# A change to a kernel

A Trainium2 kernel in raw Bass. Each change is traced through the code before it is run; then its result is given, and at the end why.

## The inputs

From the reference program:

~~~python
kernel_name = 'mk_recurrent_d2_jaxref_r8_fd8f37'
~~~

The reference program's inputs, by name, type and shape:

~~~text
L0_attn_x: float32 [4, 512, 512]
L0_attn_wq: float32 [512, 512]
L0_attn_wk: float32 [512, 128]
L0_attn_wv: float32 [512, 128]
L0_attn_wo: float32 [512, 512]
L0_ffn_W_gate: float32 [512, 8]
L0_ffn_b_gate: float32 [8]
L0_ffn_W_e: float32 [8, 512, 512]
L0_ffn_b_e: float32 [8, 512]
L1_attn_Lambda_ri: float32 [64, 2]
L1_attn_p_ri: float32 [64, 2]
L1_attn_q_ri: float32 [64, 2]
L1_attn_Vc_ri: float32 [64, 64, 2]
L1_attn_Ct_ri: float32 [1, 64, 2]
L1_attn_Bp: float32 [64, 1]
L1_attn_D: float32 [1]
L1_attn_log_step: float32 [1]
L1_ffn_weight: float32 [512, 512]
L1_ffn_weight_scale_inv: float32 [4, 4]
L1_ffn_bias: float32 [512]
~~~

## The kernel

This version passes the check below. Parts that the changes do not touch are left out, as marked.

~~~python
from contextlib import ExitStack
import numpy as np
import concourse.bass as bass
from concourse import mybir
from concourse.alu_op_type import AluOpType as ALU
ACT = mybir.ActivationFunctionType
AX = mybir.AxisListType
F32 = mybir.dt.float32
BF16 = mybir.dt.bfloat16
U32 = mybir.dt.uint32
F32R = mybir.dt.float32r
I32 = mybir.dt.int32
P = 128
NB, S, D = 4, 512, 512
KB = D // P
TPB = S // P
NT = NB * TPB
H, HD, KV = 32, 16, 8
R = H // KV
E, TOPK = 8, 2
NS = 64
MT = NT * TOPK + E - 1
MPB = -(-MT // NB)
# ... lines 24 to 26 left out
KVG = 2 * KV * HD + E
NQK = KB + 1
HALF = R // 2
# ... lines 30 to 40 stand in the diff
    token_tile = 0
    for kind in PLAN:
        units.append((kind, tile if kind == "x" else token_tile))
        tile, token_tile = tile + (kind == "x"), token_tile + (kind == "o")
    assert tile == MT
    work, at = {}, 0
    for b in range(NB):
        for h, counts in enumerate(QUARTERS[b]):
            for gap, n in enumerate(counts):
                work[b, h, gap] = [(*divmod(q, KB),) for q in range(at, at + n)]
                at += n
    assert at == KB * len(units)
# ... lines 53 to 69 stand in the diff
    gathered, stored, loaded = {}, {}, {}
    places = {m: (b * KV + h, slot) for (b, h, slot), tiles in TURNS.items() for m in tiles}
    for m in range(MT):
        g, slot = places[m - 2] if m > 1 else (0, 1)
        q = 2 * g + 1 if slot == 0 else 2 * (g + 1)
        loaded.setdefault(divmod(q, 2), []).append(m)
        q -= 2 if m > 3 else 1
        stored.setdefault(divmod(q, 2), []).append(m)
        gathered.setdefault((q // 2, 0) if q > 1 and q % 2 else (max(q // 2 - 1, 0), 2), []).append(m)
    return gathered, stored, loaded
GATHERED, STORED, LOADED = rows_plan()
# ... lines 81 to 87 stand in the diff
NFIRST = COLS["minus"][1]
def constants():
    c = np.zeros((P, NCONST), np.float32)
    def put(name, a):
        c[:, COLS[name][0]:COLS[name][1]] = np.asarray(a, np.float32).reshape(-1, COLS[name][1] - COLS[name][0])
    p = np.arange(P)
    put("ident", np.eye(P))
# ... lines 95 to 104 left out
    put("i128", P * np.arange(NT)[None, :])
    put("tile", np.arange(MT)[None, :])
    put("i128m", P * np.arange(MT + 1)[None, :])
    put("iota", (p % KB * 32 + p // KB)[None, :])
    put("tilenum", np.arange(TOPK * NT)[None, :] % NT)
    put("part", p)
# ... lines 111 to 116 stand in the diff
    return c, dft.astype(np.float32)
def due(n):
    return not isinstance(n, int) or n > 0
# ... lines 120 to 128 left out
    def one(self):
        self.k += 1
        return 1
    def count(self):
        n = self.base + self.k
        assert n > 0
        return n if self.loop is None else (self.loop - self.start) * self.per + n
# ... lines 136 to 145 left out
def build(nc, x_d, wq_d, wk_d, wv_d, wo_d, wg_d, bg_d, we_d, be_d, lam_d, p_d, q_d, vct_d, ct_d, bp_d, dd_d,
          step_d, wft_d, sc_d, bf_d, const_d, dft_d, out_d):
    ctx = ExitStack()
    with ctx:
# ... lines 150 to 155 left out
        def sems(name, n):
            return [sem(f"{name}{i}") for i in range(n)]
# ... lines 158 to 162 left out
        qk_d = nc.dram_tensor("turned_parts", [NB, 2, NQK * P, S], F32).ap()
# ... lines 164 to 168 left out
        def const(name):
            return cst[:, COLS[name][0]:COLS[name][1]]
        ident = const("ident")
# ... lines 172 to 182 left out
        kt = sb("kt", [P, 2, 2, S], F32R)
# ... lines 184 to 186 left out
        number_b = sb("number_b", [P, TOPK * NT], BF16)
        d_c = sb("d_c", [P, 1])[:, :]
        roots = sb("roots", [P, 2, KB])
        slots = sb("slots", [P, TOPK, NT], U32)
        slots_i = sb("slots_i", [P, MT], U32)
        eid_i = sb("eid_i", [1, MT], I32)
# ... lines 193 to 199 stand in the diff
        def take(shape, dt=F32, restart=None):
            if restart is not None:
                used[0] = restart
            n = int(np.prod(shape[1:]))
            words = n if dt in (F32, U32, I32) else (n + 1) // 2
            a = arena[:, used[0]:used[0] + words]
            used[0] += words
            assert used[0] <= NAR, used[0]
            if dt != F32:
                a = a.bitcast(dt)
            names = "abcdef"[:len(shape) - 1]
            if len(shape) > 2:
                a = a.rearrange(f"p ({' '.join(names)}) -> p {' '.join(names)}",
                                **{m: k for m, k in zip(names, shape[1:])})
            return a
        bank = [ps(f"bank{i}", [P, D])[:, :] for i in range(6)]
# ... lines 216 to 218 left out
        def parts(name, shape, space, word):
            return nc.alloc_sbuf_tensor_at(name, shape, F32R, offset=starts[space] + 4 * word)
        a_load, a_rest = sem("a_load"), sem("a_rest")
        a_ones, a_cast = sem("a_ones"), sem("a_cast")
        a_wq, a_w = sems("a_wq", 2), sem("a_w")
        a_x = sems("a_x", TPB)
        a_stat = sems("a_stat", 2)
        a_rstd = sems("a_rstd", 2)
        a_xn = sems("a_xn", 2)
        a_store = sems("a_store", TPB)
        a_tr = sems("a_tr", 2)
        a_xt = sems("a_xt", 2)
        a_xl = sems("a_xl", 2)
        a_high, a_low = sem("a_high"), sem("a_low")
        a_q = sems("a_q", 2)
        a_kvg = sems("a_kvg", 2)
        a_rope = sems("a_rope", 2)
        a_add = sems("a_add", 2)
        a_v = sem("a_v")
        a_qt, a_qh, a_ql = sem("a_qt"), sem("a_qh"), sem("a_ql")
        a_ps = sems("a_ps", 2)
        dve_steps, pool_steps = sem("dve_steps"), sem("pool_steps")
# ... lines 241 to 285 left out
        first, second = picks[:, 0], picks[:, 1]
# ... lines 287 to 322 left out
        def sp_a(e):
# ... lines 324 to 329 left out
            e.dma_start(wkvg[:, :, 0:KV * HD], wk_d.rearrange("(k p) n -> p k n", p=P)).then_inc(a_w, 16)
            e.dma_start(wkvg[:, :, KV * HD:2 * KV * HD], wv_d.rearrange("(k p) n -> p k n", p=P)).then_inc(a_w, 16)
            e.dma_start(wkvg[:, :, 2 * KV * HD:], wg_d.rearrange("(k p) n -> p k n", p=P)).then_inc(a_w, 16)
# ... lines 333 to 336 left out
            for part in range(3):
                e.dma_start(be_f[32 * part:32 * part + E, :], be_d).then_inc(be_load, 16)
# ... lines 339 to 343 left out
            for b in range(NB):
                for u in range(TPB):
                    store_and_load(b, u, b < NB - 1)
                    if u >= 2 and b > 0:
# ... lines 348 to 358 stand in the diff
                shape = [P, TPB, E, E]
                above, equal, rank = above_of, equal_of, rank_of
                if piece == 0:
# ... lines 362 to 370 left out
                if piece == 1:
                    e.wait_ge(dve_steps, st.count())
                    lower = const("lower").rearrange("p (e j) -> p e j", e=E).unsqueeze(1).to_broadcast(shape)
                    v.tensor_tensor(equal, equal, lower, ALU.mult).then_inc(dve_steps, st.one())
                    e.wait_ge(dve_steps, st.count())
                    v.tensor_tensor(above, above, equal, ALU.add).then_inc(dve_steps, st.one())
                if piece == 2:
                    e.wait_ge(dve_steps, st.count())
                    v.tensor_reduce(rank, above, AX.X, ALU.add).then_inc(dve_steps, st.one())
                if piece == 3:
# ... lines 381 to 385 left out
                    v.tensor_tensor(chosen_b[:, of_all, :], f, s, ALU.add).then_inc(r_chosen, 1)
# ... lines 387 to 398 left out
            def low(b, u):
# ... lines 400 to 402 left out
                v.tensor_tensor(xl[:, u % 2].rearrange("p k t -> p (k t)"), turned_x(b, u)[:, :],
                                xh[:, u % 2].rearrange("p k t -> p (k t)").bitcast(F32), ALU.subtract).then_inc(a_xl[u % 2], 1)
            def rotate(b, u, name, last=None):
# ... lines 406 to 408 left out
                for i, table in enumerate(("cos", "sin")):
                    o4 = rt[:, u % 2, i, off:off + w].rearrange("p (h c d) -> p h c d", h=heads, c=2)
                    tab = const(table)[:, u * 8:u * 8 + 8].unsqueeze(1).unsqueeze(1)
                    if last is not None and i == 1:
                        e.wait_ge(dve_steps, st.count())
                        v.tensor_tensor(o4, x4, tab.to_broadcast([P, heads, 2, 8]), ALU.mult).then_inc(last, 1)
                    else:
                        v.tensor_tensor(o4, x4, tab.to_broadcast([P, heads, 2, 8]), ALU.mult).then_inc(dve_steps, st.one())
            def gate_of(b, u):
                return v.tensor_tensor(logit[:, b * TPB + u, :], ps_kvg[u % 2][:, 2 * KV * HD:KVG], bgb, ALU.add)
            def rope(b, u):
                if due(at := 4 * (nth(b, u) - 1)):
                    e.wait_ge(a_add[u % 2], at)
                if (b, u) == LAST:
                    rotate(b, u, "k")
# ... lines 424 to 430 stand in the diff
                for n in side_jobs(b, u)[0]:
                    maxima(e, 0, 0, n)
                rotate(b, u, "k")
                if (b, u) == (1, 3):
                    e.wait_ge(s4_b, 1)
                    v.tensor_copy(right_b[:, 0], bank[5][:, 3 * P:3 * P + 2 * NS].rearrange("p (n c) -> p n c", c=2)).then_inc(s4_be, 1)
# ... lines 437 to 439 left out
            def turned_low(b, u):
                e.wait_ge(a_qh, b * TPB + u + 1)
                high, low = (qk_parts[:, u // 2, c, :, (u % 2) * P:(u % 2 + 1) * P] for c in (0, 1))
                v.tensor_tensor(low, qk_turned, high.bitcast(F32), ALU.subtract).then_inc(a_ql, 1)
# ... lines 444 to 446 left out
            def sequence(b, more):
                for u in range(TPB):
                    if u == 3:
                        turned_low(b, 0)
                    elif due(b):
# ... lines 452 to 458 stand in the diff
                    rope(b, u)
                    for n in side_jobs(b, u)[1]:
# ... lines 461 to 487 left out
            for n in (4, 5, 6):
                maxima(e, 0, 1, n)
# ... lines 490 to 499 stand in the diff
            for dst, src in ((lam_b, lam_d), (left_b[:, 0], ct_d.rearrange("o n c -> (o n) c")), (left_b[:, 1], q_d), (right_b[:, 1], p_d)):
                e.dma_start(dst, src.partition_broadcast(P)).then_inc(s4_load, 16)
# ... lines 502 to 505 left out
        def numerators(e, st, c):
# ... lines 507 to 514 left out
            v.tensor_tensor(num[:, c], num[:, c], num_t, ALU.add if c == 0 else ALU.subtract).then_inc(dve_steps, st.one())
            e.wait_ge(dve_steps, st.count())
        def dve_s4(e, st, b, h):
# ... lines 518 to 521 left out
            piece, h = divmod(at, 6)
# ... lines 523 to 530 left out
            if h == 0:
                if piece == 0:
                    e.wait_ge(s4_step, 1)
                v.tensor_copy(col[:, 0:4], tab[:, :, bass.ds(piece, 1)]).then_inc(dve_steps, st.one())
# ... lines 535 to 539 left out
                v.tensor_scalar(den_r, lam_r, col[:, 4:5], col[:, 0:1], ALU.mult, ALU.add).then_inc(dve_steps, st.one())
                v.tensor_scalar(den_a, lam_i, col[:, 3:4], None, ALU.mult).then_inc(dve_steps, st.one())
                v.tensor_scalar(den_i, lam_r, col[:, 5:6], col[:, 1:2], ALU.mult, ALU.add).then_inc(dve_steps, st.one())
# ... lines 543 to 557 left out
            for c, x, y, op in ((0, n_r, n_i, ALU.add), (1, n_i, n_r, ALU.subtract)):
# ... lines 559 to 561 left out
                if h == 3 + 2 * c:
                    tt(big[2], big[0], big[1], op)
                    v.tensor_reduce(part_sum[:, c], big[2], AX.X, ALU.add).then_inc(dve_steps, st.one())
# ... lines 565 to 612 left out
        def dve_tap_parts(e):
            e.wait_ge(s4_parts, 1)
            nc.vector.tensor_copy(tap_parts, bank[5]).then_inc(s4_taken, 1)
        def dve_taps(e, st):
# ... lines 617 to 619 left out
            v.tensor_copy(taps[:, P:P + D], bank[5]).then_inc(dve_steps, st.one())
            e.wait_ge(dve_steps, st.count())
            v.tensor_tensor(taps[:, P:P + 1], taps[:, P:P + 1], d_c, ALU.add).then_inc(s4_row, 1)
        def pe_s4(e):
            t = nc.tensor
            e.wait_ge(s4_bw, 1)
            t.matmul(bank[5][:, 3 * P:3 * P + 2 * NS], bp_w[0:NS, :], vct[0:NS].rearrange("p n c -> p (n c)"), start=True, stop=True).then_inc(s4_b, 1)
        def pe_taps(e, c):
# ... lines 628 to 636 left out
            if c == 1:
                e.wait_ge(s4_taken, 1)
                t.matmul(bank[5], const("sel")[:, 0:1].to_broadcast([P, P]), tap_parts, start=True, stop=True).then_inc(s4_taps, 1)
# ... lines 640 to 644 left out
        BIAS = [(0, "round"), (1, "round"), (2, "round"), (1, "rest"), (2, "rest"), (1, "round"), (2, "round"), (2, "rest"), (2, "round")]
        def bias_part(e, n):
            part, step = BIAS[n]
            rows = slice(32 * part, 32 * part + E)
# ... lines 649 to 651 left out
            if step == "round":
                nc.gpsimd.tensor_copy(be3[rows, :], be_f[rows, :]).then_inc(m_be, 1)
            else:
                nc.gpsimd.tensor_tensor(be_f[rows, :], be_f[rows, :], be3[rows, :], ALU.subtract).then_inc(m_be, 1)
            e.wait_ge(m_be, n + 1)
        def pool_a(e, st):
            g = nc.gpsimd
            e.wait_ge(a_load, 16)
            def inverse_root(b, u):
                e.wait_ge(a_stat[u % 2], nth(b, u))
                g.tensor_tensor(rstd[:, u, :], mv[:, u, 1:2], const("eps"), ALU.add).then_inc(pool_steps, st.one())
                g.tensor_tensor(shift[:, u, :], mv[:, u, 0:1], const("minus"), ALU.mult).then_inc(pool_steps, st.one())
                e.wait_ge(pool_steps, st.count())
                g.tensor_tensor(rstd[:, u, :], rstd[:, u, :], const("half"), ALU.pow).then_inc(pool_steps, st.one())
                e.wait_ge(pool_steps, st.count())
                g.tensor_tensor(shift[:, u, :], shift[:, u, :], rstd[:, u, :], ALU.mult).then_inc(a_rstd[u % 2], 1)
# ... lines 668 to 676 stand in the diff
                g.memset(vb[:, :, :, HD + 1:], 0.0).then_inc(b_init, 1)
                e.wait_ge(b_init, 4)
            def add(b, u):
# ... lines 680 to 708 left out
        def act_a(e):
# ... lines 710 to 727 left out
            def value_columns(b, u):
                e.wait_ge(a_rope[u % 2], nth(b, u))
                nc.scalar.copy(v_tok[:, b, u, :], ps_kvg[u % 2][:, KV * HD:2 * KV * HD]).then_inc(a_v, 1)
# ... lines 731 to 741 left out
            def sequence(b, more):
                for u in range(TPB):
# ... lines 744 to 760 left out
                    if (b, u) == (1, 0):
                        e.wait_ge(a_rest, 32)
                        nc.scalar.copy(tri_b[:, :], const("tri")).then_inc(a_cast, 1)
                        nc.scalar.copy(number_b[:, :], const("tilenum")).then_inc(a_cast, 1)
                    if (b, u) == (1, 1):
                        e.wait_ge(s4_load, 128)
                        nc.scalar.activation(bp_w[0:NS, :], ident[0:NS, :], ACT.Identity, bias=bp_c[0:NS, :], scale=0.0).then_inc(s4_bw, 1)
                        nc.scalar.activation(inv_step, log_step, ACT.Exp, scale=-1.0).then_inc(s4_step, 1)
                    if (b, u) == (1, 2):
                        nc.scalar.copy(sel_e[:, :, :], const("sel").unsqueeze(2).to_broadcast([P, E, P])).then_inc(a_cast, 1)
# ... lines 771 to 786 left out
            for n in range(4):
                exps(e, 0, 0, n)
            turned_high(NB - 1, 2)
            for n in range(4, 8):
                exps(e, 0, 0, n)
# ... lines 792 to 798 stand in the diff
        def pe_a(e):
            t = nc.tensor
            e.wait_ge(a_ones, 1)
            keep_awake(18, bank[7])
# ... lines 803 to 873 left out
            values(e, 0, 0, ORDER[0])
            scores(e, (8,), (0, 1), (), None)
            values(e, 0, 0, ORDER[1])
            scores(e, (9,), (0, 1), (), None)
            e.wait_ge(b_e, NJ)
            keep_awake(9, bank[2])
# ... lines 880 to 886 stand in the diff
            def tt(out, a, b, op):
                v.tensor_tensor(out, a, b, op).then_inc(dve_steps, st.one())
                e.wait_ge(dve_steps, st.count())
            def total(out, a):
                v.tensor_reduce(out, a, AX.X, ALU.add).then_inc(dve_steps, st.one())
# ... lines 892 to 898 left out
            lower = compared[:, 0:E * E].rearrange("p (e j) -> p e j", e=E)
            tt(lower, tiles_of.unsqueeze(1).to_broadcast([P, E, E]), const("lower").rearrange("p (e j) -> p e j", e=E), ALU.mult)
            total(end_b, lower)
            v.tensor_tensor(end_a, end_b, tiles_of, ALU.add).then_inc(dve_steps, st.one())
            v.scalar_tensor_tensor(out=pos, in0=end_b.unsqueeze(1).to_broadcast([P, NT, E]), scalar=float(P), in1=ahead,
                                   op0=ALU.mult, op1=ALU.add).then_inc(dve_steps, st.one())
# ... lines 905 to 907 left out
            v.tensor_copy(slots[:, :, :], slot_f).then_inc(dve_steps, st.one())
            e.wait_ge(dve_steps, st.count())
            v.tensor_scalar(slot_r, slots[:, :, :], P - 1, None, ALU.bitwise_and).then_inc(dve_steps, st.one())
# ... lines 911 to 914 left out
        def dve_tiles(e, st):
# ... lines 916 to 918 left out
            v.tensor_tensor(of_tile[:, :, 0, :], slot_q.rearrange("p k n -> p (k n)").unsqueeze(2).to_broadcast(shape),
                            const("i128m")[:, 0:MT].unsqueeze(1).to_broadcast(shape), ALU.is_equal).then_inc(dve_steps, st.one())
# ... lines 921 to 924 left out
            v.tensor_scalar(of_tile[:, :, 0, :], of_tile[:, :, 0, :], const("part"), None, ALU.mult).then_inc(r_tile, 1)
        def dve_places(e):
            shape = [P, ON_DVE, P]
            nc.vector.tensor_tensor(of_place[:, 0:ON_DVE], slot_p.rearrange("p k n -> p (k n)")[:, 0:ON_DVE].unsqueeze(2).to_broadcast(shape),
                                    const("iota").unsqueeze(1).to_broadcast(shape), ALU.is_equal).then_inc(r_place, 1)
# ... lines 930 to 937 left out
        def dve_tokens(e, st):
            v = nc.vector
            e.wait_ge(r_back, 1)
            v.tensor_scalar(eid_f, of_slot[:, MT:2 * MT], float(P), None, ALU.mult).then_inc(dve_steps, st.one())
            e.wait_ge(dve_steps, st.count())
            v.tensor_tensor(eid_f, eid_f, of_slot[:, 0:MT], ALU.add).then_inc(r_tokens, 1)
# ... lines 944 to 947 left out
        def dve_experts(e, st):
# ... lines 949 to 954 left out
            v.tensor_reduce(eid_f, cmp, AX.X, ALU.add).then_inc(dve_steps, st.one())
            e.wait_ge(dve_steps, st.count())
            v.tensor_scalar(eid_f, eid_f, float(E - 1), None, ALU.min).then_inc(dve_steps, st.one())
# ... lines 958 to 980 left out
        qt = parts("qt", [P, 2, 2, HALF, S], "arena", 0)
        take([P, 2, 2, HALF, S], restart=0)
        pt = take([P, 2, len(BLOCKS), HALF, P], restart=4352)
        vb = take([P, TPB, KV, VW])
        NG = KV
        QB = S // 32
        oe = take([P, QB, VW])
        o2 = take([P, QB, 2 * HD])
        PAIRS = NG // 2
        ot = take([P, PAIRS + 1, TPB, P])
        OT_END = used[0]
        xr = [s_tok[:, NB - 1, u] for u in (1, 2, 3)]
        xg = [take([P, D])]
# ... lines 994 to 1002 stand in the diff
        left_b = take([P, 2, NS, 2])
        right_b = take([P, 2, NS, 2])
# ... lines 1005 to 1012 left out
        sums = take([P, 2, KB, 4])
        hx = take([P, 6, KB, 2])
# ... lines 1015 to 1021 stand in the diff
        b_s1, b_m, b_mx = sem("b_s1"), sem("b_m"), sem("b_mx")
        b_s2, b_e, b_sel, b_pv = sem("b_s2"), sem("b_e"), sem("b_sel"), sem("b_pv")
        b_o, b_on, b_o2 = sem("b_o"), sem("b_on"), sem("b_o2")
        b_p, b_s = sem("b_p"), sem("b_s")
        m_xt, m_y, m_ye = sem("m_xt"), sem("m_y"), sem("m_ye")
        m_x, m_xs, m_xl, m_st = sems("m_x", 3), sems("m_xs", 3), sems("m_xl", 2), sems("m_st", 2)
# ... lines 1028 to 1033 stand in the diff
        S1_BANK = (bank[0], bank[1], bank[5])
        S2_BANK = (bank[2], bank[3], bank[6])
        PROJECT_BANK = (7, 1, 6, 3)
        m_be = sem("m_be")
        def nth_of(per, b, h, k):
            return b * (NG * per) + (h * per + k)
        def next_group(b, h, n):
            return b + (h + n) // NG, (h + n) % NG
# ... lines 1042 to 1045 left out
        def load_first(e):
            e.wait_ge(b_init, 4)
            for half in range(2):
                e.wait_ge(a_ps[half], 16)
            q_rows = qk_d[0][:, 0:R * HD, :].rearrange("c (s i r) t -> c s i (r t)", s=2, r=HALF)
            k_rows = qk_d[0][:, D:D + 2 * HD, :].rearrange("c (g i) t -> c i g t", g=2)
            for s in range(2):
                for piece, (of_q, of_k) in enumerate(((0, 0), (0, 1), (1, 0))):
# ... lines 1054 to 1064 stand in the diff
                    e.wait_ge(a_xn[par], NT // 2)
            if not due(b) and h == 2:
                for u in (2, 3):
# ... lines 1068 to 1086 stand in the diff
                if due(at := nth_of(4, b, 0, 0)):
                    e.wait_ge(b_pv, at)
                e.wait_ge(a_v, (b + 1) * TPB)
                alone(e)
                g.tensor_copy(vb[:, :, :, 0:HD], v_tok[:, b].rearrange("p t (h d) -> p t h d", h=KV)).then_inc(b_v, 1)
            def select(b, h, j):
                e.wait_ge(b_e, nth_of(NJ, b, h, SELECT_AFTER[j]))
                alone(e)
                diag = pt[:, :, BLOCKS.index((j, j))]
                g.affine_select(out=diag, in_=diag, compare_op=ALU.is_ge, fill=0.0, base=0,
                                pattern=[[0, 2], [0, HALF], [1, P]], channel_multiplier=-1).then_inc(b_sel, 1)
# ... lines 1098 to 1119 left out
            def next_gather(b, h, slot):
                for m in GATHERED.get((b * NG + h, slot), ()):
                    gather(m)
            values(0)
            for b in range(NB):
                go(b)
# ... lines 1126 to 1136 stand in the diff
            scores_in = s1_bank(b, h, n)
            at, heads = 0, (0, 1) if kind == 4 else (kind % 2,) * 2
            queries = QUERIES_OF[kind]
            for r, q in zip(heads, queries):
                w = P * (q + 1)
                part = scores_in[:, at:at + w]
                i = v.tensor_tensor_reduce(out=part, in0=part, in1=const("mask")[:, S - w:], scale=1.0, scalar=LOWEST, op0=ALU.add, op1=ALU.max,
# ... lines 1144 to 1165 stand in the diff
                e.wait_ge(b_pv, nth_of(4, b, h, 4))
                if due(at := nth_of(1, b, h, 0)):
                    e.wait_ge(b_on, at)
                v.transpose(oe.rearrange("p q c -> p (q c)"), bank[4]).then_inc(b_o, 1)
            def normalise(b, h):
                e.wait_ge(b_o, nth_of(1, b, h, 1))
                v.reciprocal(rsum, oe[:, :, HD]).then_inc(dve_steps, st.one())
# ... lines 1173 to 1177 left out
            def pair_rows(b, i):
                e.wait_ge(b_on, nth_of(1, b, 2 * i, 2))
# ... lines 1180 to 1195 left out
            def go(b):
                for h in range(1 if b == 0 else 0, NG):
# ... lines 1198 to 1219 stand in the diff
                    if (b, h) == (NB - 1, NG - 1):
                        dve_tap_parts(e)
# ... lines 1222 to 1235 left out
        def projected(e, b, u, from_bank=7):
            e.wait_ge(b_p, b * TPB + (u + 1))
            nc.scalar.copy(s_tok[:, b, u, :], bank[from_bank]).then_inc(b_s, 1)
        def exps(e, b, h, n):
            s, i = n % 2, n // 2
            e.wait_ge(b_s2, nth_of(NJ, b, h, n + 1))
            if due(at := nth_of(4, b, h, VALUES_OF[i] - 4)):
                e.wait_ge(b_pv, at)
            first, second = (BLOCKS.index(block) for block in PAIRED[i])
            nc.scalar.activation(pt[:, s, first:second + 1:second - first].rearrange("p c r q -> p c (r q)"),
                         s2_bank(b, h, n).rearrange("p (c x) -> p c x", c=2), ACT.Exp, scale=HD ** -0.5).then_inc(b_e, 1)
        def act_b(e):
            a = nc.scalar
            def expert_y(m):
# ... lines 1250 to 1252 left out
                a.activation(yo[:, m % 2, :], bank[7], ACT.Relu).then_inc(m_ye, 1)
            def results(b, h, *gaps):
                for kind, n in ended(b, h, *gaps):
                    if kind == "x":
                        expert_y(n)
                    else:
# ... lines 1259 to 1278 stand in the diff
                    for half in range(2):
                        e.wait_ge(a_ps[half], 16 * NB)
            for u in range(2):
                gate(e, 0, u)
        def scores(e, of_first, g1, of_second, g2):
            for n in range(max(len(of_first), len(of_second))):
                if g1 is not None and n < len(of_first):
                    scores_1(e, *g1, of_first[n])
                if g2 is not None and n < len(of_second):
# ... lines 1288 to 1302 stand in the diff
                e.wait_ge(b_m, at)
            stack = qt_first if alone_in_bank else qt[:, h // 2 % 2, h % 2]
            rows = slice(64 * s, 64 * s + ROWS)
            r, queries = None if kind == 4 else kind % 2, QUERIES_OF[kind]
            at = 0
            for x, q in enumerate(queries):
# ... lines 1309 to 1313 left out
        def scores_2(e, b, h, n):
            t = nc.tensor
            s, i = n % 2, n // 2
            if n == 0:
                e.wait_ge(b_mr, nth_of(32, b, h, 32))
            if (b, h) == (0, 1) and n == 0:
                e.wait_ge(a_ql, NT)
                e.wait_ge(b_e, NJ)
# ... lines 1322 to 1324 left out
            rows = slice(64 * s, 64 * s + ROWS + 2)
            pair = PAIRED[i]
            queries = qt[rows, h // 2 % 2, h % 2].rearrange("p r (t q) -> p t r q", q=P)
            def keys(j):
                return kt[rows, h // 2 % 2, h % 2, j * P:(j + 1) * P]
            if pair[0][0] == pair[1][0]:
                j, q = pair[0]
                i = t.matmul(to, keys(j), queries[:, q:q + 2], start=True, stop=True)
            else:
                for x, (j, q) in enumerate(pair):
                    i = t.matmul(to[:, x * HALF * P:(x + 1) * HALF * P], keys(j), queries[:, q],
                                 start=(x == 0), stop=True, skip_group_check=True)
            i.then_inc(b_s2, 1)
# ... lines 1338 to 1349 stand in the diff
                    e.wait_ge(b_v, b + 1)
            e.wait_ge(b_e, nth_of(NJ, b, h, VALUES_AFTER[j]))
            e.wait_ge(b_sel, nth_of(4, b, h, ORDER.index(j) + 1))
            at = BLOCKS.index((j, j))
            for r in range(R):
                i = nc.tensor.matmul(bank[4][VW * r:VW * (r + 1), j * P:], vb[:, j, h, :], pt[:, r // HALF, at:at + TPB - j, r % HALF, :],
                             start=(j == ORDER[0]), stop=(j == ORDER[-1]), skip_group_check=True)
            i.then_inc(b_pv, 1)
        def pe_b(e):
# ... lines 1359 to 1361 left out
            def bank_free(n):
                if n > 0:
                    kind, done = UNITS[n - 1]
                    e.wait_ge(m_ye if kind == "x" else b_s, done + 1)
            def expert(m, k):
                if k == 0:
                    if m == 0:
                        e.wait_ge(r_slot_rows, 1)
                        e.wait_ge(r_eid, 1)
                        e.wait_ge(e_load, 16 * KB * E)
# ... lines 1372 to 1380 left out
            def project(b, u, k, to=7):
                if u == 0 and k == 0:
                    e.wait_ge(b_wo, 16 * 2 * R)
# ... lines 1384 to 1387 left out
            def quarters(b, h, gap):
                for n, k in WORK[b, h, gap]:
                    kind, at = UNITS[n]
                    if k == 0:
                        bank_free(n)
                    if kind == "x":
                        expert(at, k)
                    else:
                        project(at // TPB, at % TPB, k)
            ex = {}
            def go(b):
# ... lines 1399 to 1417 stand in the diff
                    for u, k in taken[first:end]:
                        if (u, k) == (0, 0):
                            e.wait_ge(m_ye, MT)
                        if (u, k) == (1, 0):
                            e.wait_ge(b_me, NB * NG)
                        if (u, k) == (2, 0):
                            e.wait_ge(b_e, NB * NG * NJ)
                        project(b, u, k, PROJECT_BANK[u])
                e.wait_ge(b_m, NB * NG * NJ)
# ... lines 1427 to 1447 left out
        def sp_b(e):
# ... lines 1449 to 1459 left out
            def stores(b, h, *gaps):
                for kind, m in ended(b, h, *gaps):
                    if kind == "x":
                        e.wait_ge(m_ye, m + 1)
                        e.dma_start(y_t[m], yo[:, m % 2, :]).then_inc(m_st[m % 2], 16)
            def go(b):
                for h in range(NG):
# ... lines 1467 to 1477 stand in the diff
                    if (b, h) in WEIGHTS:
                        out_weights(WEIGHTS.index((b, h)))
# ... lines 1480 to 1492 left out
            def out_weights(r):
                for g in range(2):
                    at = VW * r + HD * g
                    e.dma_start(wo[at:at + HD], wo_d.rearrange("(k g r d) n -> g r d k n", g=2, r=R, d=HD)[g, r]).then_inc(b_wo, 16)
            for s in range(2):
                maximum_rows(e, 0, 0, s)
            for par in range(2):
# ... lines 1500 to 1506 stand in the diff
        c_y = w_e[:, 2:4].rearrange("p e (t k) d -> p (e t) k d", k=TOPK)
        dft = [v_tok.rearrange("p b u n -> p (b u n)").rearrange("p (k n) -> p k n", k=KB), s_tok[:, NB - 1]]
        c_xn = w_e[:, 6, 0:2]
        c_g, c_o = c_g_o[:, 0:2], c_g_o[:, 2:4]
        c_xh = parts("c_xh", [P, 2, KB, P], "arena", 0)
        c_xl = parts("c_xl", [P, 2, KB, P], "arena", 2 * D)
# ... lines 1513 to 1525 left out
        c_lo = sems("c_lo", 2)
        c_ld, c_ga = sems("c_ld", TPB), sems("c_ga", TPB)
        c_gate, c_x1, c_stat, c_root, c_r, c_n = (sems(n, 2) for n in ("c_gate", "c_x1", "c_stat", "c_root", "c_r", "c_n"))
        c_tr, c_te, c_lin, c_conv, c_pre, c_sil, c_prod, c_done = (
            sems(n, 2) for n in ("c_tr", "c_te", "c_lin", "c_conv", "c_pre", "c_sil", "c_prod", "c_done"))
        c_out = sems("c_out", TPB)
        def gate(e, b, u):
            e.wait_ge(c_ga[u], b * 32 + 32)
            nc.scalar.activation(c_y[:, u, 1, :], c_y[:, u, 0, :], ACT.Silu, scale=1.0 / TOPK).then_inc(c_gate[u % 2], 1)
        def sp_c(e):
            e.wait_ge(m_y, MT)
# ... lines 1537 to 1562 left out
        def rows(e, b, u):
            if not due(b) and not due(u):
                e.wait_ge(m_y, MT)
                for par in range(2):
                    e.wait_ge(m_st[par], 16 * ((MT + 1 - par) // 2))
# ... lines 1568 to 1852 left out
~~~

## The check

Each version is built for the chip and then run in the instruction-level simulator with its race detector on. The run must end, and the outputs must be finite and agree with the reference within bounds. A version can fail by a data race, a semaphore race, a deadlock, NaN or inf, wrong values, a read of memory that it has not written, or a refusal by the build. The simulator fills memory that was never written with NaN and refuses most reads of bytes that still belong to an earlier tile.

## Change 1, to the kernel above

~~~diff
--- before.py
+++ after.py
@@ -30,11 +30,11 @@
 BLOCKS = [(j, t) for j in range(TPB) for t in range(j, TPB)]
 PAIRED = [((0, 0), (0, 1)), ((0, 2), (0, 3)), ((2, 2), (2, 3)), ((1, 1), (3, 3)), ((1, 2), (1, 3))]
 ORDER = [0, 2, 3, 1]
-GAPS = 5
+GAPS = 4
 PLAN = "x" * 12 + ("ooxoo" + "x" * 9) * 2 + "ooxoo" + "x" * 6
-SIX, EIGHT = (2, 1, 1, 1, 1), (2, 2, 1, 1, 2)
+SIX, MIDDLE, FRONT = (2, 2, 2, 0), (2, 4, 2, 0), (4, 2, 2, 0)
 NONE = (0,) * GAPS
-SIZES = [NONE, (0, 0, 0, 2, 2)] + [SIX, EIGHT] * 12 + [SIX, SIX] + [SIX, EIGHT, (2, 2, 1, 1, 0), NONE]
+SIZES = [NONE, (0, 0, 2, 2)] + [SIX, MIDDLE, SIX, FRONT] * 6 + [SIX, SIX] + [SIX, MIDDLE, SIX, NONE]
 QUARTERS = [SIZES[KV * b:KV * (b + 1)] for b in range(NB)]
 def schedule():
     units, tile = [], 0
@@ -53,17 +53,17 @@
     return units, work
 UNITS, WORK = schedule()
 def times_of(k):
-    return {UNITS[n][1]: 4 * (b * KV + h) + min(gap, 3) for (b, h, gap), quarters in WORK.items() for n, q in quarters
+    return {UNITS[n][1]: GAPS * (b * KV + h) + gap for (b, h, gap), quarters in WORK.items() for n, q in quarters
             if q == k and UNITS[n][0] == "x"}
 def ended(b, h, *gaps):
     return [UNITS[n] for gap in gaps for n, k in WORK[b, h, gap] if k == KB - 1]
 def turns():
     first, last, at = times_of(0), times_of(KB - 1), {}
     for m in range(MT):
-        t = first[m] - 2 + m if m < 2 else max(first[m] - 2, last[m - 2])
-        t += -1 if t % 2 == 0 and (m < 2 or t > last[m - 2]) else t % 2 == 0
-        assert t < first[m]
-        at.setdefault((t // (4 * KV), t // 4 % KV, t % 4 // 2), []).append(m)
+        free = last[m - 2] if m > 1 else GAPS
+        slots = [t for t in range(free, first[m]) if t % GAPS in (1, 2)]
+        t = max([t for t in slots if t < first[m] - 1] or slots)
+        at.setdefault((t // (GAPS * KV), t // GAPS % KV, t % GAPS - 1), []).append(m)
     return at
 TURNS = turns()
 def rows_plan():
@@ -81,7 +81,7 @@
 COLS = {}
 _at = 0
 for _name, _n in (("ident", P), ("half", 1), ("eps", 1), ("minus", 1), ("mask", S), ("tri", P), ("cos", TPB * 8), ("sin", TPB * 8), ("s4", 16),
-                  ("lower", E * E), ("i128", NT), ("i128m", MT + 1), ("tile", MT), ("iota", P), ("tilenum", TOPK * NT), ("part", 1), ("sel", E)):
+                  ("lower", E * E), ("i128", NT), ("i128m", MT + 1), ("tile", MT), ("iota", P), ("tilenum", TOPK * NT), ("part", 1), ("sel", E), ("less", 1)):
     COLS[_name] = (_at, _at + _n)
     _at += _n
 NCONST = _at
@@ -111,6 +111,7 @@
     put("half", -0.5)
     put("eps", EPS)
     put("minus", -1.0)
+    put("less", -1.0 * (p // 8 % 8 == 1))
     put("sel", np.arange(E)[None, :] == p[:, None] % 32)
     ang = 2 * np.pi * ((np.arange(D)[:, None] * np.arange(D)[None, :]) % D) / D
     dft = np.stack([np.cos(ang), -np.sin(ang)]) / D
@@ -193,7 +194,7 @@
         be3 = sb("be3", [P, D], BF16)
         sel_e = sb("sel_e", [P, E, P], BF16)
         inv_step = sb("inv_step", [P, 1])[:, :]
-        NAR = 18440
+        NAR = 18640
         starts["arena"] = aligned(nc.sbuf_base)
         arena = sb("arena", [P, NAR])
         used = [0]
@@ -348,11 +349,13 @@
                         store_parts(e, b - 1, u - 2)
                     if (b, u) == (NB - 2, 0):
                         load_first(e)
-            load_stacks(e, 0, 0)
+            for h in (0, 1):
+                load_stack(e, 0, h)
         def dve_a(e, st):
             v = nc.vector
             v.memset(ones_b[:, :], 1.0).then_inc(a_ones, 1)
             v.memset(be3[:, :], 0.0).then_inc(dve_steps, st.one())
+            v.memset(m_cols, 0.0).then_inc(dve_steps, st.one())
             e.wait_ge(a_load, 16)
             def ranks(b, piece):
                 of_all = slice(b * TPB, (b + 1) * TPB)
@@ -424,7 +427,7 @@
                     gate_of(b, u).then_inc(dve_steps, st.one())
                     for piece in range(TPB):
                         ranks(b, piece)
-                    maxima_rows(e, 0, 0)
+                    maxima_rows(e, st, 0, 0)
                     rotate(b, u, "q", a_rope[u % 2])
                     return
                 rotate(b, u, "q")
@@ -452,7 +455,7 @@
                         turned_low(b - 1, u + 1)
                     ahead(b, u, more, 3, statistics)
                     if (b, u) == LAST:
-                        maxima_parts(e, st, 0, 0)
+                        maxima_columns(e, 0, 0)
                         ranks(b - 1, u)
                     ahead(b, u, more, 1, low)
                     ahead(b, u, more, 3, moments)
@@ -490,10 +493,10 @@
             turned_low(NB - 1, 3)
             for n in range(7, NJ):
                 maxima(e, 0, 1, n)
-            maxima_parts(e, st, 0, 1)
-            maxima_rows(e, 0, 1)
+            maxima_columns(e, 0, 1)
+            maxima_rows(e, st, 0, 1)
             dve_experts(e, st)
-            for n in (0, 1):
+            for n in (0, 1, 2):
                 maxima(e, 0, 2, n)
             st.close()
         def act_s4_loads(e):
@@ -668,9 +671,9 @@
             def constant_columns():
                 e.wait_ge(a_rstd[0], 2)
                 e.wait_ge(a_rstd[1], 1)
-                g.memset(kt[32:64].bitcast(F32), 1.0).then_inc(b_init, 1)
+                g.memset(kt[32:64].bitcast(F32), -1.0).then_inc(b_init, 1)
                 e.wait_ge(b_init, 1)
-                g.memset(kt[96:P].bitcast(F32), 1.0).then_inc(b_init, 1)
+                g.memset(kt[96:P].bitcast(F32), -1.0).then_inc(b_init, 1)
                 e.wait_ge(b_init, 2)
                 g.memset(vb[:, :, :, HD:HD + 1], 1.0).then_inc(b_init, 1)
                 e.wait_ge(b_init, 3)
@@ -792,7 +795,6 @@
             turned_high(NB - 1, 3)
             for n in (8, 9):
                 exps(e, 0, 0, n)
-            maximum_rows(e, 0, 1, 1)
         def keep_awake(n, to):
             for _ in range(n):
                 nc.tensor.matmul(to, ones_b[:, :], ones_b[:, :].unsqueeze(1).to_broadcast([P, KB, P]), start=True, stop=True, skip_group_check=True)
@@ -880,7 +882,7 @@
             turn_maxima(e, 0, 1)
             for j in ORDER[2:]:
                 values(e, 0, 0, j)
-            scores(e, (0, 1), (0, 2), (), None)
+            scores(e, (0, 1, 2), (0, 2), (), None)
             keep_awake(6, bank[2])
         def dve_slots(e, st):
             v = nc.vector
@@ -994,9 +996,11 @@
         xgt = take([P, 2, D])
         yo = take([P, 2, D])
         row_max = take([P, R, TPB])
-        m_parts = parts("m_parts", [P, 2, 2, HALF * TPB], "arena", used[0])
-        take([P, 2, 2, HALF * TPB])
-        m_rows = take([P, P])[0:2 * 2 * HALF * TPB]
+        m_cols = take([P, 2, 8, HALF * TPB])
+        m_high = parts("m_high", [P, P], "arena", used[0])
+        take([P, P])
+        m_rows = parts("m_rows", [P, P], "arena", used[0])
+        take([P, P])
         rsum = take([P, QB])
         be_f = take([P, D])
         xg += [be_f]
@@ -1015,7 +1019,7 @@
         w_r, w_i, sq = (take([P, KB]) for _ in range(3))
         b_init = sem("b_init")
         b_first = sem("b_first")
-        b_ld = sems("b_ld", 2)
+        b_ld = sems("b_ld", 4)
         b_wo = sem("b_wo")
         b_v = sem("b_v")
         b_tm, b_me, b_mr = sem("b_tm"), sem("b_me"), sem("b_mr")
@@ -1028,6 +1032,7 @@
         NJ = len(BLOCKS)
         ROWS = 3 * HD
         NLD = 2 * 3 * 2
+        LOADS = 2 * 2 * 2
         SELECT_AFTER = [max(n for n in range(NJ) if (j, j) in PAIRED[n // 2]) + 1 for j in range(TPB)]
         VALUES_AFTER = [max(n for n in range(NJ) for t in range(j, TPB) if (j, t) in PAIRED[n // 2]) + 1 for j in range(TPB)]
         VALUES_OF = [max(ORDER.index(j) for j, _ in pair) + 1 for pair in PAIRED]
@@ -1054,11 +1059,11 @@
                     at = 64 * s + HD * piece
                     e.dma_start(kt[at:at + HD, 0].bitcast(F32), k_rows[of_k]).then_inc(b_first, 16)
                     e.dma_start(qt_first[at:at + HD].bitcast(F32).rearrange("i r t -> i (r t)"), q_rows[of_q, s]).then_inc(b_first, 16)
-        def load_stacks(e, b, h):
+        def load_stack(e, b, h):
             e.wait_ge(b_init, 4)
             for half in range(2):
                 e.wait_ge(a_ps[half], 16 * (b + 1))
-            if due(at := nth_of(NJ, b, h, -2 * NJ)):
+            if due(at := nth_of(NJ, b, h, -3 * NJ)):
                 e.wait_ge(b_s2, at)
             if not due(b) and h == 0:
                 for par in range(2):
@@ -1068,19 +1073,20 @@
                     e.wait_ge(a_store[u], 16 * NB)
                 for par in range(2):
                     e.wait_ge(a_kvg[par], NT // 2)
-            buf = h // 2 % 2
-            q_rows = qk_d[b][:, R * HD * h:R * HD * (h + 2), :].rearrange("c (g s i r) t -> c s i g (r t)", g=2, s=2, r=HALF)
-            k_rows = qk_d[b][:, D + HD * h:D + HD * (h + 2), :].rearrange("c (g i) t -> c i g t", g=2)
+            keys, queries, loaded = kt[:, h // 2 % 2, h % 2], qt[:, h // 2 % 2, h % 2], b_ld[h % 4]
+            k_rows = qk_d[b][:, D + HD * h:D + HD * (h + 1), :]
+            q_rows = qk_d[b][:, R * HD * h:R * HD * (h + 1), :].rearrange("c (s i r) t -> s c i (r t)", s=2, r=HALF)
             for s in range(2):
-                for piece, (of_q, of_k) in enumerate(((0, 0), (0, 1), (1, 0))):
-                    at = 64 * s + HD * piece
-                    if (b, h) != (0, 0):
-                        e.dma_start(kt[at:at + HD, buf].bitcast(F32), k_rows[of_k]).then_inc(b_ld[buf], 16)
-                    e.dma_start(qt[at:at + HD, buf].bitcast(F32).rearrange("i g r t -> i g (r t)"), q_rows[of_q, s]).then_inc(b_ld[buf], 16)
+                at = 64 * s
+                if b or h > 1:
+                    e.dma_start(keys[at:at + 2 * HD].bitcast(F32), k_rows).then_inc(loaded, 16)
+                    e.dma_start(keys[at + 2 * HD:at + ROWS].bitcast(F32), k_rows[0]).then_inc(loaded, 16)
+                e.dma_start(queries[at:at + HD].bitcast(F32).rearrange("i r t -> i (r t)"), q_rows[s, 0]).then_inc(loaded, 16)
+                e.dma_start(queries[at + HD:at + ROWS].bitcast(F32).rearrange("i r t -> i (r t)"), q_rows[s]).then_inc(loaded, 16)
         def maximum_rows(e, b, h, s):
             e.wait_ge(b_me, nth_of(1, b, h, 1))
             at = 64 * s + ROWS
-            e.dma_start(qt[at:at + 2, h // 2 % 2, h % 2].bitcast(F32), m_rows[8 * TPB // 2 * s:8 * TPB // 2 * (s + 1), :]).then_inc(b_mr, 16)
+            e.dma_start(qt[at:at + 2, h // 2 % 2, h % 2].bitcast(F32), m_rows[64 * s:64 * s + 2 * HALF * TPB].bitcast(F32)).then_inc(b_mr, 16)
         def pool_b(e, st):
             g = nc.gpsimd
             def values(b):
@@ -1126,11 +1132,13 @@
             st.close()
         QUERIES_OF = ((3,), (3,), (2, 0), (2, 0), (1, 1))
         LOWEST = -3.0e38
-        def first_half(n):
-            return (n + 1) % 2, n // 2
+        def first_half(b, h, n):
+            return (n + (b * NG + h < 2)) % 2, n // 2
+        def turned_at(b, h):
+            return bank[(0, 1)[h] if b * NG + h < 2 else 4][:, 0:P]
         def maxima(e, b, h, n):
             v = nc.vector
-            s, kind = first_half(n)
+            s, kind = first_half(b, h, n)
             if n == 0 and due(at := nth_of(1, b, h, 0)):
                 e.wait_ge(b_mx, at)
             e.wait_ge(b_s1, nth_of(NJ, b, h, n + 1))
@@ -1144,22 +1152,19 @@
                                            accum_out=row_max[:, HALF * s + r, q:q + 1])
                 at += w
             i.then_inc(b_m, 1)
-        def maxima_parts(e, st, b, h):
+        def maxima_columns(e, b, h):
+            e.wait_ge(b_m, nth_of(NJ, b, h, NJ))
+            rows = row_max.rearrange("p (s r) t -> p s (r t)", s=2)
+            nc.vector.tensor_copy(m_cols[:, :, 0:2], rows.unsqueeze(2).to_broadcast([P, 2, 2, HALF * TPB])).then_inc(b_mx, 1)
+        def maxima_rows(e, st, b, h):
             v = nc.vector
-            e.wait_ge(b_m, nth_of(NJ, b, h, NJ))
-            if due(at := nth_of(1, b, h, 0)):
-                e.wait_ge(b_tm, at)
-            e.wait_ge(dve_steps, st.count())
-            rows = row_max.rearrange("p (s r) t -> p s (r t)", s=2)
-            v.tensor_scalar(m_parts[:, :, 0], rows, -1.0, None, ALU.mult).then_inc(dve_steps, st.one())
-            e.wait_ge(dve_steps, st.count())
-            v.scalar_tensor_tensor(out=m_parts[:, :, 1], in0=rows, scalar=-1.0, in1=m_parts[:, :, 0].bitcast(F32),
-                                   op0=ALU.mult, op1=ALU.subtract).then_inc(b_mx, 1)
-        def maxima_rows(e, b, h):
             e.wait_ge(b_tm, nth_of(1, b, h, 1))
             if due(at := nth_of(32, b, h, 0)):
                 e.wait_ge(b_mr, at)
-            nc.vector.tensor_copy(m_rows, S1_BANK[nth_of(NJ, b, h, NJ + 2) % 3][0:2 * 2 * HALF * TPB, 0:P]).then_inc(b_me, 1)
+            v.tensor_copy(m_high[:, :], turned_at(b, h)).then_inc(dve_steps, st.one())
+            e.wait_ge(dve_steps, st.count())
+            v.scalar_tensor_tensor(out=m_rows[:, :], in0=m_high[:, :].bitcast(F32), scalar=const("less"), in1=turned_at(b, h),
+                                   op0=ALU.mult, op1=ALU.add).then_inc(b_me, 1)
         def dve_b(e, st):
             v = nc.vector
             def rows_of(b, h):
@@ -1198,22 +1203,22 @@
                     following = next_group(b, h, 1) if b * NG + h + 1 < NB * NG else None
                     after = next_group(b, h, 2) if b * NG + h + 2 < NB * NG else None
                     if following:
-                        for n in (2, 3, 4):
+                        for n in (3, 4, 5, 6):
                             maxima(e, *following, n)
                     done, later = next_group(b, h, -1), h > 0 and following
                     rows_of(*done)
                     if not later:
                         divided(*done)
                     if following:
-                        for n in range(5, NJ):
+                        for n in (7, 8, 9):
                             maxima(e, *following, n)
-                        maxima_parts(e, st, *following)
+                        maxima_columns(e, *following)
                     for m in TURNS.get((b, h, 0), ()):
                         expert_x(m)
                     if following:
-                        maxima_rows(e, *following)
+                        maxima_rows(e, st, *following)
                     if after:
-                        for n in (0, 1):
+                        for n in (0, 1, 2):
                             maxima(e, *after, n)
                     if later:
                         divided(*done)
@@ -1259,20 +1264,15 @@
                         projected(e, n // TPB, n % TPB)
             def go(b):
                 for h in range(1 if b == 0 else 0, NG):
-                    for n in (0, 1, 2):
+                    for n in (0, 1, 2, 3):
                         exps(e, b, h, n)
                     results(b, h, 0)
-                    for n in (3, 4, 5):
+                    for n in (4, 5, 6):
                         exps(e, b, h, n)
                     results(b, h, 1)
-                    for n in (6, 7):
+                    for n in (7, 8, 9):
                         exps(e, b, h, n)
-                    results(b, h, 2)
-                    if b * NG + h + 1 < NB * NG:
-                        maximum_rows(e, *next_group(b, h, 1), 1)
-                    for n in (8, 9):
-                        exps(e, b, h, n)
-                    results(b, h, 3, 4)
+                    results(b, h, 2, 3)
             for b in range(NB):
                 go(b)
                 if b == 0:
@@ -1288,15 +1288,14 @@
                     scores_2(e, *g2, of_second[n])
         def scores_1(e, b, h, n):
             t = nc.tensor
-            s, kind = first_half(n)
+            s, kind = first_half(b, h, n)
             alone_in_bank = (b, h) == (0, 0)
             if n == 0 and alone_in_bank:
                 e.wait_ge(b_first, 16 * NLD)
             elif n == 0:
-                buf = h // 2 % 2
-                e.wait_ge(b_ld[buf], b * (2 * 16 * NLD) + 16 * NLD * (h // 4 + 1) - (16 * NLD // 2 if buf == 0 else 0))
-            if n == 2 and due(at := nth_of(1, b, h, 0)):
-                e.wait_ge(b_me, at)
+                e.wait_ge(b_ld[h % 4], 16 * LOADS * (2 * b + h // 4 + 1) - (16 * LOADS // 2 if h % 4 < 2 else 0))
+            if n == 2 and b == 0 and h in (1, 2):
+                e.wait_ge(b_me, h)
             if (b, h) == (0, 1) and n == 0:
                 e.wait_ge(b_m, NJ)
             elif due(at := nth_of(NJ, b, h, n if alone_in_bank else n - 2)):
@@ -1338,12 +1337,15 @@
         def turn_maxima(e, b, h):
             t = nc.tensor
             e.wait_ge(b_mx, nth_of(1, b, h, 1))
-            t.transpose(S1_BANK[nth_of(NJ, b, h, NJ + 2) % 3][0:2 * 2 * HALF * TPB, 0:P], m_parts.rearrange("p s c x -> p (s c x)").bitcast(F32), ident)\
-                .then_inc(b_tm, 1)
+            if due(at := nth_of(1, b, h, -1)):
+                e.wait_ge(b_o, at)
+            t.transpose(turned_at(b, h), m_cols.rearrange("p s c x -> p (s c x)"), ident).then_inc(b_tm, 1)
         def values(e, b, h, j):
             if j == 0:
                 if (b, h) == (0, 0):
                     e.wait_ge(r_slot_rows, 1)
+                if 0 < b * NG + h < NB * NG - 1:
+                    e.wait_ge(b_me, nth_of(1, b, h, 2))
                 if due(at := nth_of(1, b, h, 0)):
                     e.wait_ge(b_o, at)
                 if h == 0:
@@ -1399,19 +1401,16 @@
                 for h in range(1 if b == 0 else 0, NG if b < NB - 1 else NG - 1):
                     following = next_group(b, h, 1)
                     after = next_group(b, h, 2) if b * NG + h + 2 < NB * NG else None
-                    scores(e, (2, 3, 4), following, (0, 1, 2), (b, h))
+                    scores(e, (3, 4, 5, 6), following, (0, 1, 2, 3), (b, h))
                     quarters(b, h, 0)
-                    scores(e, (5, 6, 7), following, (3, 4, 5), (b, h))
+                    scores(e, (7, 8, 9), following, (4, 5, 6), (b, h))
                     quarters(b, h, 1)
-                    scores(e, (8, 9), following, (6, 7), (b, h))
-                    values(e, b, h, 0)
+                    turn_maxima(e, *following)
+                    scores(e, (0, 1, 2), after, (7, 8, 9), (b, h))
                     quarters(b, h, 2)
-                    turn_maxima(e, *following)
-                    scores(e, (0, 1), after, (8, 9), (b, h))
+                    for j in ORDER:
+                        values(e, b, h, j)
                     quarters(b, h, 3)
-                    for j in ORDER[1:]:
-                        values(e, b, h, j)
-                    quarters(b, h, 4)
             def last_group(b, h):
                 taken = (0, 0), (0, 1), (0, 2), (1, 0), (1, 1), (1, 2), (2, 0), (2, 1), (2, 2), (3, 0), (3, 1), (3, 2)
                 def fill(first, end):
@@ -1467,11 +1466,12 @@
                     stores(b, h, 0, 1)
                     shuffles(b, h, 0)
                     if b * NG + h + 1 < NB * NG:
-                        maximum_rows(e, *next_group(b, h, 1), 0)
-                    if h % 2 and b * NG + h + 3 < NB * NG:
-                        load_stacks(e, *next_group(b, h, 3))
+                        for s in range(2):
+                            maximum_rows(e, *next_group(b, h, 1), s)
+                    if b * NG + h + 4 < NB * NG:
+                        load_stack(e, *next_group(b, h, 4))
                     shuffles(b, h, 1)
-                    stores(b, h, 2, 3, 4)
+                    stores(b, h, 2, 3)
                     transform(b, h)
                     if (b, h) in STORES:
                         store_parts(e, NB - 1, STORES.index((b, h)))
@@ -1500,7 +1500,8 @@
                 e.wait_ge(a_kvg[par], NT // 2)
             for x in (E - 2, E - 1):
                 load_expert(e, x)
-            load_stacks(e, 0, 2)
+            for h in (2, 3):
+                load_stack(e, 0, h)
             for b in range(NB):
                 go(b)
         w_lin, c_x, c_g_o = w_e[:, 0], w_e[:, 1], w_e[:, 7]
~~~

### Trace

1. Hunks in order.
- Schedule: `GAPS` 5 to 4, new `SIZES`, new `times_of` and `turns`.
- Constants: new column `less`. `NAR` grows by 200 words.
- SP: `load_stacks(e, 0, 0)` becomes `load_stack` for h = 0 and 1.
- DVE: memset of `m_cols`. `maxima_parts` becomes `maxima_columns`, and `maxima_rows` now splits high and low. Three early maxima for (0,2).
- Pool: the constant rows of `kt` become -1.
- ACT: its `maximum_rows` calls are removed.
- Buffers: `m_cols`, `m_high`, `m_rows`. `b_ld` goes from 2 to 4 semaphores.
- Heads: `first_half` parity. `turned_at` uses banks 0, 1 and then 4.
- PE: new waits in `scores_1`, `turn_maxima`, `values`; new order in `go`.
- SP: both `maximum_rows` halves, and a load four groups ahead.

2. Does the schedule total still hold? `SIZES` has 2 + 24 + 2 + 4 = 32 entries. The quarters are 4 + 6*28 + 12 + 20 = 204. `PLAN` has 12 + 28 + 5 + 6 = 51 units, times 4 = 204, of which 39 are "x" = MT. `assert at == KB * len(units)` holds.

3. Turn times by hand.
- Unit 0 has first 6, last 7. Unit 1 has 8, 9. Unit 2 has 10, 12. Unit 3 has 13, 13. Unit 6 is wholly at 20, unit 7 has 21, 22.
- m=0: slots [5], so (0,1,0). m=1: 6, so (0,1,1). m=2: 9. m=3: 10. m=4: 13. m=5: 14. m=6 and m=7: both 18, at (0,4,1).
- Can m and m-2 share a slot, so that its load comes too late? The turn of m-2 is below `first[m-2]`, which is at most `last[m-2]`, the start of m's range. The times differ strictly. Loads for m=8 and 9 fall at (0,5) slot 0, after turns at (0,4,1), and their own turns are at (0,5,1). No cycle appears in the printed lines.

4. Is the algebra of the maxima right? `m_cols` is [P,2,8,8], so the transposed row is 64s + 8c + x. `less` is -1 where p//8%8 == 1, which is c=1. Hence c=0 gives the rounded turned value and c=1 gives turned minus high. With `kt` at -1, the scores lose the maximum, as before. The DMA takes rows 64s to 64s+15, 16 by 128 = 2048 elements, into 2 by 2 by 512. The slots c = 2 to 7 are zeroed by `v.memset(m_cols, 0.0)`, which a `dve_steps` wait follows. The `scalar_tensor_tensor` has one PSUM tensor and a [P,1] SBUF scalar, legal by the Trainium skill's PSUM page.

5. Bank 4 is now shared between the turned maxima and the outputs.
- `turn_maxima` for group g+1 waits `b_o` >= g, so the output of g-1 has been read.
- `values` of group g, j=0, waits `b_me` at g+2, so the rows of g+1 have been read.
- g=1: b_o 1, b_me 3. g=30: b_me 32. g=31 has no later turn. PE runs `turn_maxima` before `values`, and DVE's `maxima_rows` needs only `b_tm`, so there is no cycle.
- Group 0 uses bank 0; item 12 (group 1, n=2) is the first later item on bank 0 and waits b_me 1. Group 1 uses bank 1; item 22 waits b_me 2. These close.

6. Reuse of `m_cols`, `m_high`, `m_rows`. A new column copy follows the prior `maxima_rows`, which waited on `b_tm`. `m_high` and `m_rows` are rewritten after `b_mr` >= 32g, and the DMAs behind it waited on `b_me`. Closed.

7. Stack reuse. At group g SP loads g+4 after b_s2 >= 10(g+1), meaning all second scores of g are complete. For g=0 that is 10. Rows 48 and 49 are written by `maximum_rows` at a later SP place. Keys: 32 rows take c=0 and c=1, the third 16 take c=0; queries take c0, then c0 and c1. This matches the old pieces.

8. Load counts. Per `load_stack`, 2*4 = 8 DMAs give 128. For (0,0) and (0,1), only 2*2 = 4 give 64. The wait for (0,1) is 128 - 64 = 64 on `b_ld[1]`; for (0,2) 128 on `b_ld[2]`; for (0,4) 256 - 64 = 192 on `b_ld[0]`. The counts agree.

9. Who waits for the queries of group (0,0)? They are written by `e.dma_start(queries[at:at + HD]...).then_inc(loaded, 16)` with `loaded` = `b_ld[0]`, into `qt[:, 0, 0]`. `scores_1` of (0,0) waits `b_first` and reads `qt_first`. `scores_2` of (0,0) reads `qt[rows, 0, 0]`; its printed wait is `b_mr` >= 32, which the two maximum-row DMAs into rows 48, 49, 112 and 113 raise.

10. Before the change, `scores_1(0,1)` n=0 waited on `b_ld[0]` at 96. That was one semaphore for both heads' queries, so second scores of (0,0) issued after it were covered. Now the same place waits on `b_ld[1]` at 64, which only the four DMAs of head 1 raise. The first printed PE wait on `b_ld[0]` is for group (0,4), at 192.

11. Does another chain order it? SP issues the head 0 loads before the head 1 loads and before `maximum_rows`. The Trainium skill's DMA page says that completion is not FIFO per issuing engine, and only the full increment says that the data landed. So neither `b_ld[1]` nor `b_mr` proves head 0's queries. SP itself has no printed wait on `b_ld`.

12. Could an unseen line close it? Lines 1322 to 1324 of `scores_2` and 803 to 873 of `pe_a` are left out and untouched. An old explicit wait there at `b_ld[0]` >= 96 would exceed 64 until the load of (0,4), which itself waits b_s2 >= 10, so it would hang instead. The printed lines give no covering wait.

13. Space: `m_cols`, `m_high` and `m_rows` take 384 words where 160 stood, +224 against `NAR` +200. The total cannot be formed from the printed lines.

14. Weighing: the schedule, bank 4, and maxima close. The open access is PE's read of `qt[:, 0, 0]` in `scores_2(0,0)` against the four query DMAs on `b_ld[0]`. It should be met as a data race on SBUF early in the run. The doubt lies in the unseen lines and in how the detector orders DMAs of one queue.

Verdict before the run: it fails with a data race (chance of passing: 36 in 100).

### Result

The version passed the check. It also gave the right result on a Trainium2 chip.

## Why change 1 passed

A near version deadlocked:

~~~text
DeadlockException: Deadlock detected!
simulate(): machine quiescent with 14 timeline(s) still parked — deadlock:
  Core 0: PE waits for DVE, DVE waits for PE.
  The program has branches, so an instruction said to be still to come may never run.
  Core 0: PE is stuck at I-7187 (EventSemaphore, just before kernel.py:1357): b_me (Sem179) is 1 and must be >= 2. DVE I-1595 (TensorScalarPtr, kernel.py:1166) would add 1, but comes 11 instructions after I-1584, where DVE is stuck; 30 more instructions would add to it.
  Core 0: DVE is stuck at I-1584 (CustomDveAnt, kernel.py:1151): b_s1 (Sem181) is 18 
~~~

From that version to this one:

~~~diff
--- before.py
+++ after.py
@@ -1345,5 +1345,5 @@
                 if (b, h) == (0, 0):
                     e.wait_ge(r_slot_rows, 1)
-                if b * NG + h + 1 < NB * NG:
+                if 0 < b * NG + h < NB * NG - 1:
                     e.wait_ge(b_me, nth_of(1, b, h, 2))
                 if due(at := nth_of(1, b, h, 0)):
~~~

The delicate place is bank 4, which now holds both turned maxima and outputs. `if 0 < b * NG + h < NB * NG - 1:` keeps its sharing safe without stopping PE. For groups 1 to 30, `values` waits until the next group's turned rows are read (`b_me` 3 to 32).

Group 0 needs no such wait: `turned_at` puts group 1's maxima in bank 1, not bank 4.

The near version kept the wait there. In `pe_a`, `values(e, 0, 0, ORDER[0])` comes before `scores(e, (8,), (0, 1), (), None)`. PE therefore needed `b_me` 2, while DVE stood in `maxima` with `b_s1` at 18: ten items of group 0 and eight of group 1. DVE needed item 19, which PE issues only after `values`. That is the printed cycle.

The forecast race on `qt[:, 0, 0]` is likely closed by the wait of `b_ld[1]` at 64. Each head-1 stack includes a 16-partition, 16-row query DMA, hence 16 engines by the Trainium skill's DMA page. Its increments are strongly ordered after every earlier write of the same engine, and head 0's loads were issued earlier on SP. PE's order of that wait and `scores_2` of group 0 is not printed.

The trace in hindsight. The forecast was wrong. Step 11 said that "neither `b_ld[1]` nor `b_mr` proves head 0's queries". It took "completion is not FIFO per issuing engine" as covering every pair. The page's example is a later DMA on one engine behind an earlier one on 16. Here `queries[at:at + HD]` has 16 partitions in both heads, so the later DMA's full count includes a strongly ordered increment from each of the 16 engines. For `b_mr` alone the doubt stands: two destination partitions give at most two engines.

Step 10 is sound as worded: it speaks only of second scores issued after the head-1 wait, and the printed lines do not show that order.

Step 5 tested g=1 and g=30 but never g=0, the one trip where the new wait would have hung and where `0 <` acts. Its statement that `maxima_rows` "needs only `b_tm`" was also false: for group g it waits for `b_mr` at 32g too, as step 6 says. That wait needs only the maximum-row DMAs of earlier groups, which follow earlier `b_me` counts. The printed order in `pe_a` together with `turned_at` shows both the danger and why skipping is sound. The race that the trace named was not reported in this version.

To carry over. When a new wait guards a shared PSUM bank, run it for the prologue group as well, checking both that the bank is shared there and that the increment does not depend on work queued behind the wait. Before calling a moved DMA wait a race, compare the engines that the earlier and later DMAs use.
